# A change to a kernel

A Trainium2 kernel in Tile for eight cores. Each change is traced through the code before it is run; then its result is given, and at the end why.

## The inputs

From the reference program:

~~~python
kernel_name = 'mk_adaln_d2_jaxref_r8_f1f854'
~~~

The reference program's inputs, by name, type and shape, before any split over the cores:

~~~text
L0_attn_hidden_states: bfloat16 [2, 512, 512]
L0_attn_wq: bfloat16 [512, 512]
L0_attn_bq: bfloat16 [512]
L0_attn_wk: bfloat16 [512, 512]
L0_attn_bk: bfloat16 [512]
L0_attn_wv: bfloat16 [512, 512]
L0_attn_bv: bfloat16 [512]
L0_attn_wl: bfloat16 [512, 512]
L0_attn_bl: bfloat16 [512]
L0_ffn_base_w: bfloat16 [512, 512]
L0_ffn_base_b: bfloat16 [512]
L0_ffn_A: bfloat16 [64, 512]
L0_ffn_B: bfloat16 [16, 512, 64]
L0_ffn_router_w: bfloat16 [16, 512]
L0_c: bfloat16 [2, 512]
L0_wmod: bfloat16 [512, 3072]
L1_attn_w_qa: bfloat16 [512, 192]
L1_attn_g_qa: bfloat16 [192]
L1_attn_w_qb: bfloat16 [192, 6144]
L1_attn_w_kva: bfloat16 [512, 128]
L1_attn_g_kva: bfloat16 [64]
L1_attn_w_kvb: bfloat16 [64, 8192]
L1_attn_w_o: bfloat16 [4096, 512]
L1_ffn_W: bfloat16 [512, 512]
L1_ffn_lora_A: bfloat16 [32, 512]
L1_ffn_lora_B: bfloat16 [512, 32]
L1_ffn_magnitude: bfloat16 [512]
L1_c: bfloat16 [2, 512]
L1_wmod: bfloat16 [512, 3072]
~~~

## The kernel

This version passes the check below. Parts that the changes do not touch are left out, as marked.

~~~python
import numpy as np
import concourse.bass as bass
from concourse import mybir
BF = mybir.dt.bfloat16
F32 = mybir.dt.float32
ACT = mybir.ActivationFunctionType
ALU = mybir.AluOpType
AX = mybir.AxisListType.X
ALL8 = ("core_a", "core_b", "hbm")
def input_shard_spec():
    return {
        "L0_attn_hidden_states": ("core_a", ("core_b", "hbm"), None),
        "L0_wmod": (None, ALL8),
        "L1_wmod": (None, ALL8),
        "L0_attn_wq": (ALL8, None),
        "L0_attn_wk": (ALL8, None),
# ... lines 17 to 37 left out
        out[r, :, 0:64] = c
        out[r, :, 64:128] = s
        out[r, 0:64, 128:256] = c.T
        out[r, 64:128, 128:256] = c.T
        out[r, 0:64, 256:384] = s.T
        out[r, 64:128, 256:384] = s.T
    return out
def _consts():
    sele = np.zeros((16, 8, 128), np.float32)
    for i in range(8):
        for e2 in range(2):
            sele[2 * i + e2, i, 64 * e2 : 64 * e2 + 64] = 1.0
    return sele.reshape(16, 1024)
def kernel(tc, ins, outs):
    nc = tc.nc
    out = outs[0]
    from contextlib import ExitStack
    with ExitStack() as ctx:
        sb = ctx.enter_context(tc.sbuf_pool(name="sb", bufs=1))
        wk2 = ctx.enter_context(tc.sbuf_pool(name="wk2", bufs=2))
        wk4 = ctx.enter_context(tc.sbuf_pool(name="wk4", bufs=4))
        wk8 = ctx.enter_context(tc.sbuf_pool(name="wk8", bufs=8))
        pp = ctx.enter_context(tc.psum_pool(name="pp", bufs=1))
        TAGS = {
            "ln0xn": "lnxn", "ln1xn": "lnxn", "ln2xn": "lnxn", "ln3xn": "lnxn",
            "h0hf": "hf", "h1hf": "hf", "h0hi": "hi", "h1hi": "hi", "h2hi": "hi", "h3hi": "hi",
            "h0lo": "lo", "h1lo": "lo", "x4": "lo", "dg00": "dgA", "dg10": "dgA", "dg01": "dgB", "dg11": "dgB",
            "row00": "rowA", "row10": "rowA", "row01": "rowB", "row11": "rowB",
            "sS": "qz", "t4": "hf", "pT": "kz", "x2": "qT", "x3": "kT", "vz": "vz", "ctx_t": "vz", "cx": "vT",
            "kbd": "big", "L1W": "big", "wqk": "wqk", "effw": "wqk", "wvb": "wvb", "wsq": "wvb",
        }
        def T(shape, dt, name):
            return sb.tile(shape, dt, name=name, tag=TAGS.get(name, name))
        PB = {"A": 3, "B": 2, "O": 1, "T": 1, "Z": 1}
# ... lines 72 to 97 stand in the diff
        wm = [T([128, 4, 384], BF, f"wm{l}") for l in range(2)]
# ... lines 99 to 110 stand in the diff
        for i, n in enumerate(["L0_attn_bq", "L0_attn_bk", "L0_attn_bv", "L0_ffn_base_b"]):
            sp(out=brow[i : i + 1, :], in_=ins[n][:].rearrange("(o n) -> o n", o=1))
        idf = T([128, 128], F32, "idf")
        idb = T([128, 128], BF, "idb")
        zz = T([128, 512], BF, "zz")
        nhalf = T([128, 1], F32, "nhalf")
        phalf = T([128, 1], F32, "phalf")
        qz = T([128, 32, 32], F32, "qz")
        kz = T([128, 32, 32], F32, "kz")
        kbd = T([128, 4, 1024], F32, "kbd")
        vbd = T([128, 4, 17, 32], F32, "vbd")
        warm = T([128, 1], F32, "warm")
        nc.gpsimd.memset(idf[:], 0.0)
        nc.gpsimd.affine_select(out=idf[:], in_=idf[:], compare_op=ALU.not_equal, fill=1.0, base=0, pattern=[[-1, 128]], channel_multiplier=1)
        nc.vector.memset(zz[:], 0.0)
        nc.vector.tensor_copy(out=idb[:], in_=idf[:])
        nc.vector.memset(nhalf[:], -0.5)
        nc.vector.memset(phalf[:], 0.5)
        nc.scalar.activation(out=warm[:], in_=phalf[:], func=ACT.Exp)
# ... lines 130 to 136 stand in the diff
        cst_d = nc.inline_tensor(_consts(), name="cst_tab")
        cst = T([16, 1024], BF, "cst")
        def dummy(n):
# ... lines 140 to 152 stand in the diff
        for a in range(4):
# ... lines 154 to 160 stand in the diff
        nc.vector.tensor_tensor(out=csf[:], in0=psc[:, 0:16], in1=ce[:], op=ALU.mult)
        cshl = T([128, 2, 2, 4, 2], BF, "cshl")
        csv = csf[:].rearrange("p (a l b) -> p l a b", a=4, l=2)
        vcopy(out=cshl[:, :, 0, :, :], in_=csv)
        nc.vector.tensor_tensor(out=cshl[:, :, 1, :, :], in0=csv, in1=cshl[:, :, 0, :, :], op=ALU.subtract)
        def layernorm_a(xin, name, dt):
            st = T([128, 6], F32, name + "st")
            nc.vector.bn_stats(out=st[:], in_=xin[:])
            mv = T([128, 2], F32, name + "mv")
            nc.vector.bn_aggr(out=mv[:], in_=st[:])
            rs = T([128, 1], F32, name + "rs")
            nc.vector.tensor_scalar_add(rs[:], mv[:, 1:2], 1e-5)
            nc.gpsimd.tensor_tensor(out=rs[:], in0=rs[:], in1=nhalf[:], op=ALU.pow)
            return xin, mv, rs, name, dt
        def layernorm_b(t):
            xin, mv, rs, name, dt = t
            xn = T([128, 512], dt, name + "xn")
            nc.vector.tensor_scalar(out=xn[:], in0=xin[:], scalar1=mv[:, 0:1], scalar2=rs[:, 0:1], op0=ALU.subtract, op1=ALU.mult)
            return xn
        def layernorm(xin, name, dt):
            return layernorm_b(layernorm_a(xin, name, dt))
        def mod_send(l):
            sm = T([128, 6], F32, f"s_mod{l}")
            ps = P("A")
            for j in range(3):
                for a in range(4):
                    for n in range(2):
                        nc.tensor.matmul(
                            ps[:, 2 * j : 2 * j + 2],
                            lhsT=wm[l][:, a, 128 * j : 128 * j + 128],
                            rhs=cshl[:, l, n, a, :],
                            start=(a == 0 and n == 0),
                            stop=(a == 3 and n == 1),
                        )
# ... lines 195 to 205 stand in the diff
        vcopy(out=wB[0:1, 0, 0:6], in_=s_mod0[0:1, :])
        sp(out=wB[:], in_=ins["L0_ffn_B"][:, :, :].rearrange("e o r -> o e r"))
        wAR = T([80, 512], BF, "wAR")
        sp(out=wAR[0:64, :], in_=ins["L0_ffn_A"][:, :])
        sp(out=wAR[64:80, :], in_=ins["L0_ffn_router_w"][:, :])
        sp(out=wqb0[:], in_=ins["L1_attn_w_qb"][0:128, :])
        sp(out=wqb1[:], in_=ins["L1_attn_w_qb"][128:192, :])
        wkvb = T([64, 4, 256], BF, "wkvb")
        sp(out=wkvb[:], in_=ins["L1_attn_w_kvb"][:, :].rearrange("r (h d) -> r h d", h=4))
        wo = T([128, 4, 512], BF, "wo")
        sp(out=wo[:], in_=ins["L1_attn_w_o"][:, :].rearrange("(h p) n -> p h n", p=128))
        sp(out=wm[1][:], in_=ins["L1_wmod"][:, :].rearrange("(a p) n -> p a n", p=128))
        wW = T([64, 512], BF, "wW")
        sp(out=wW[:], in_=ins["L1_ffn_W"][:, :])
        lA = T([32, 512], BF, "lA")
        sp(out=lA[:], in_=ins["L1_ffn_lora_A"][:, :])
        lB = T([64, 32], BF, "lB")
        sp(out=lB[:], in_=ins["L1_ffn_lora_B"][:, :])
        magb = T([64, 1], BF, "magb")
        sp(out=magb[:], in_=ins["L1_ffn_magnitude"][:].rearrange("(p o) -> p o", o=1))
        wlat = T([128, 4, 320], BF, "wlat")
        sp(out=wlat[:, :, 0:128], in_=ins["L1_attn_w_kva"][:, :].rearrange("(a p) n -> p a n", p=128))
        sp(out=wlat[:, :, 128:320], in_=ins["L1_attn_w_qa"][:, :].rearrange("(a p) n -> p a n", p=128))
        gqb = T([128, 2], BF, "gqb")
        gq_d = ins["L1_attn_g_qa"][:].rearrange("(p o) -> p o", o=1)
        sp(out=gqb[:, 0:1], in_=gq_d[0:128, :])
        sp(out=gqb[0:64, 1:2], in_=gq_d[128:192, :])
        sp(out=gqb[64:128, 1:2], in_=gq_d[128:192, :])
# ... lines 234 to 242 stand in the diff
        nc.gpsimd.dma_start(out=rope[:], in_=rope_d[bass.ds(pid_g, 1), :, :].rearrange("a p n -> (a p) n"))
        nc.gpsimd.dma_start(out=cst[:], in_=cst_d[:, :])
        dummy(4)
        def mod_recv(l):
            m = T([128, 24], F32, f"m{l}")
            src = r_mod[l][:].rearrange("p r (j b) -> p (r j) b", j=3)
            vcopy(out=m[:].rearrange("p (k o) -> p k o", o=1), in_=src[:, :, bass.ds(bsel, 1)])
            mv = m[:].rearrange("p (h v a) -> p h v a", h=2, v=3)
            nc.vector.tensor_scalar_add(mv[:, :, 1, :], mv[:, :, 1, :], 1.0)
            return m
        def mod_gates(l, m):
            mv = m[:].rearrange("p (h v a) -> p h v a", h=2, v=3)
            g = T([128, 2, 4], F32, f"g{l}")
            sg = T([128, 2, 4], F32, f"sg{l}")
            ghl = T([128, 2, 2, 4], BF, f"ghl{l}")
            nc.vector.tensor_scalar(out=sg[:], in0=mv[:, :, 2, :], scalar1=0.0, scalar2=2.0, op0=ALU.is_ge, op1=ALU.mult)
            nc.vector.scalar_tensor_tensor(out=g[:], in0=mv[:, :, 2, :], scalar=-1.0, in1=mv[:, :, 2, :], op0=ALU.mult, op1=ALU.max)
            nc.vector.tensor_scalar_max(g[:], g[:], 0.25)
            nc.vector.scalar_tensor_tensor(out=g[:], in0=sg[:], scalar=-1.0, in1=g[:], op0=ALU.add, op1=ALU.mult)
            vcopy(out=ghl[:, 0, :, :], in_=g[:])
            nc.vector.tensor_tensor(out=ghl[:, 1, :, :], in0=g[:], in1=ghl[:, 0, :, :], op=ALU.subtract)
            return ghl
        def mod_rows(l, ghl):
            rows = []
            for h in range(2):
                ps = P("A")
                for a in range(4):
                    for n in range(2):
                        nc.tensor.matmul(
                            ps[:, 128 * a : 128 * a + 128],
                            lhsT=ghl[:, n, h, a : a + 1].to_broadcast([128, 128]),
                            rhs=idb[:],
                            start=(n == 0),
                            stop=(n == 1),
                        )
                row = T([128, 512], F32, f"row{l}{h}")
                acopy(out=row[:], in_=ps[:])
                rows.append(row)
            return rows
        def transpose_mod(xn, m, half, name, split, dum=0):
            pss = [P("A", F32 if split else BF) for _ in range(2)]
            hi = T([128, 512], BF, name + "hi")
            lo = T([128, 512], BF, name + "lo") if split else None
            hf = T([128, 512], F32, name + "hf") if split else hi
            for a in (0, 2, 1, 3):
                nc.tensor.transpose(pss[a // 2][:, 128 * (a % 2) : 128 * (a % 2) + 128], xn[:, 128 * a : 128 * a + 128], idf[:] if split else idb[:])
            if dum:
                dummy(dum)
            for a in (0, 2, 1, 3):
                s = slice(128 * a, 128 * a + 128)
                o = 12 * half + a
                i_ = pss[a // 2][:, 128 * (a % 2) : 128 * (a % 2) + 128]
                if a < 2:
                    nc.vector.tensor_scalar(out=hf[:, s], in0=i_, scalar1=m[:, o + 4 : o + 5], scalar2=m[:, o : o + 1], op0=ALU.mult, op1=ALU.add)
                else:
                    nc.scalar.activation(out=hf[:, s], in_=i_, func=ACT.Identity, scale=m[:, o + 4 : o + 5], bias=m[:, o : o + 1])
            if split:
                for s, e_ in ((slice(0, 256), vcopy), (slice(256, 512), acopy)):
                    e_(out=hi[:, s], in_=hf[:, s])
                    nc.vector.tensor_tensor(out=lo[:, s], in0=hf[:, s], in1=hi[:, s], op=ALU.subtract)
            return hi, lo
        m0 = mod_recv(0)
        hT, hTl = transpose_mod(xn0, m0, 0, "h0", True, 4)
        hTp = T([128, 512], BF, "hTp")
        hTlp = T([128, 512], BF, "hTlp")
        for a in range(4):
            s = slice(128 * a, 128 * a + 128)
            for d_, s_ in ((hTp, hT), (hTlp, hTl)):
                gcopy(out=d_[:, s].rearrange("p (c g j) -> p c g j", c=4, g=8), in_=s_[:, s].rearrange("p (j g c) -> p c g j", j=4, g=8))
# ... lines 312 to 324 stand in the diff
        nc.vector.transpose(out=kT[:], in_=kz[:].rearrange("p h d -> p (h d)"))
        psq = qkv(0, False)
        nc.scalar.mul(qz[:, :, 0:16], psq[:].rearrange("p (h d) -> p h d", h=32), 0.25)
        for j in range(4):
            s = slice(32 * j, 32 * j + 32)
            (vcopy, acopy, gcopy, vcopy)[j](out=kbd[s, j, :], in_=kT[s, :])
        s_q = T([128, 1152], BF, "s_q")
        wv0 = wqb0[:].rearrange("p (h n) -> p h n", h=4)
        wv1 = wqb1[:].rearrange("p (h n) -> p h n", h=4)
        q0 = s_q[:, 256:768].rearrange("p (k h n) -> p k h n", k=2, h=4)
        gcopy(out=q0[:, 0, :, :], in_=wv0[:, :, 128:192])
        gcopy(out=q0[:, 1, :, 0:32], in_=wv0[:, :, 160:192])
        gcopy(out=q0[:, 1, :, 32:64], in_=wv0[:, :, 128:160])
        for pr in range(2):
            q1 = s_q[64 * pr : 64 * pr + 64, 896:1152].rearrange("p (k h n) -> p k h n", k=2, h=2)
            w = wv1[:, 2 * pr : 2 * pr + 2, :]
            gcopy(out=q1[:, 0, :, :], in_=w[:, :, 128:192])
            gcopy(out=q1[:, 1, :, 0:32], in_=w[:, :, 160:192])
            gcopy(out=q1[:, 1, :, 32:64], in_=w[:, :, 128:160])
        qT = T([128, 1024], F32, "qT")
        nc.vector.transpose(out=qT[:], in_=qz[:].rearrange("p h d -> p (h d)"))
        psv = qkv(2, True)
        vz = T([128, 16, 32], F32, "vz")
# ... lines 348 to 353 stand in the diff
        qTv = qT[:].rearrange("p (h n) -> p n h", h=32)
        kbv = kbd[:].rearrange("p j (t n) -> p n j t", t=32)
        for hf_ in range(2):
            ps = P("A")
            for g in range(4):
                for c in range(4):
                    n = (hf_ * 4 + g) * 4 + c
                    nc.tensor.matmul(
                        ps[32 * c : 32 * c + 32, 128 * g : 128 * g + 128],
                        lhsT=qTv[:, n, :],
                        rhs=kbv[:, n, :, :],
                        start=True,
                        stop=True,
                        tile_position=(0, 32 * c),
                    )
            s = slice(512 * hf_, 512 * hf_ + 512)
            mx = nmx[:, 16 * hf_ : 16 * hf_ + 16]
            psv3 = ps[:].rearrange("p (g t) -> p g t", t=32)
            nc.vector.reduce_max(out=mx, in_=psv3, axis=AX)
            nc.vector.tensor_tensor(
# ... lines 374 to 382 stand in the diff
        for i in range(8):
            nc.tensor.transpose(ps[:, 64 * i : 64 * i + 64], wB[:, 2 * i : 2 * i + 2, :].rearrange("p e r -> p (e r)"), idb[0:64, 0:64])
        acopy(out=s_B[:].rearrange("p a n -> p (a n)"), in_=ps[:, 0:512])
        bcast(r_B, s_B)
        for hf_ in range(2):
            s = slice(512 * hf_, 512 * hf_ + 512)
            nc.vector.transpose(out=pT[:, s], in_=sS[:, s])
        pTv = pT[:].rearrange("p (g j h) -> p g j h", g=8, j=4)
        cx = T([128, 16, 32], F32, "cx")
        rec = T([128, 32], F32, "rec")
        vbv = vbd[:].rearrange("p c d n -> p n c d")
        for hf_ in range(2):
            ps = P("A")
            for g in range(4):
                for j in range(4):
                    nc.tensor.matmul(
                        ps[32 * j : 32 * j + 32, 68 * g : 68 * g + 68],
                        lhsT=pTv[:, hf_ * 4 + g, j, :],
                        rhs=vbv[:, (hf_ * 4 + g) * 4 + j, :, :],
                        start=True,
                        stop=True,
                        tile_position=(0, 32 * j),
                    )
            pv = ps[:, 0:272].rearrange("p (n d) -> p n d", d=17)
            rc = rec[:, 16 * hf_ : 16 * hf_ + 16]
            nc.vector.reciprocal(rc.unsqueeze(2), pv[:, :, 16:17])
            nc.vector.tensor_tensor(
                out=cx[:, :, 16 * hf_ : 16 * hf_ + 16].rearrange("p d n -> p n d"),
                in0=pv[:, :, 0:16],
                in1=rc.unsqueeze(2).to_broadcast([128, 16, 16]),
                op=ALU.mult,
            )
        ctx_t = T([128, 512], F32, "ctx_t")
        nc.vector.transpose(out=ctx_t[:].rearrange("p (h d) -> p d h", d=16), in_=cx[:])
        x1 = T([128, 512], F32, "x1")
        nc.vector.tensor_tensor(out=ctx_t[:], in0=ctx_t[:], in1=ga0[:], op=ALU.mult)
        nc.vector.tensor_tensor(out=x1[:], in0=ctx_t[:], in1=x0[:], op=ALU.add)
        ART = T([128, 4, 144], BF, "ART")
        ps = P("B", BF)
        for a in range(4):
            nc.tensor.transpose(ps[:, 80 * a : 80 * a + 80], wAR[:, 128 * a : 128 * a + 128], idb[0:80, 0:80])
        pv = ps[:, 0:320].rearrange("p (a n) -> p a n", a=4)
        acopy(out=ART[:, :, 0:64], in_=pv[:, :, 0:64])
        acopy(out=ART[:, :, 64:144], in_=pv[:, :, 0:80])
# ... lines 427 to 430 left out
        for hp in range(2):
            ps = P("B", BF)
            for h2 in range(2):
                h = 2 * hp + h2
                o = 320 * h2
                nc.tensor.transpose(ps[:, o : o + 128], wqb0[:, 192 * h : 192 * h + 128], idb[:])
                nc.tensor.transpose(ps[:, o + 128 : o + 192], wqb1[:, 192 * h : 192 * h + 128], idb[0:64, 0:64])
                nc.tensor.transpose(ps[:, o + 192 : o + 256], wkvb[:, h, 0:128], idb[0:64, 0:64])
                nc.tensor.transpose(ps[:, o + 256 : o + 320], wkvb[:, h, 128:256], idb[0:64, 0:64])
            pv = ps[:, 0:640].rearrange("p (h n) -> p h n", h=2)
            acopy(out=wT1[:, 2 * hp : 2 * hp + 2, :], in_=pv[:, :, 0:192])
            acopy(out=wkT[:, 2 * hp : 2 * hp + 2, :], in_=pv[:, :, 192:256])
            acopy(out=wvT[:, 2 * hp : 2 * hp + 2, :], in_=pv[:, :, 256:320])
        ps = P("B")
        for h in range(4):
            nc.tensor.matmul(ps[:, 64 * h : 64 * h + 64], lhsT=wT1[:, h, 0:128], rhs=wkT[:, h, :], start=True, stop=True)
        acopy(out=s_q[:, 0:256], in_=ps[:, 0:256])
        ps = P("B")
        for h in range(4):
            pr = h // 2
            nc.tensor.matmul(
                ps[64 * pr : 64 * pr + 64, 64 * (h % 2) : 64 * (h % 2) + 64],
                lhsT=wT1[:, h, 128:192],
                rhs=wkT[:, h, :],
                start=True,
                stop=True,
                tile_position=(0, 64 * pr),
            )
        acopy(out=s_q[:, 768:896], in_=ps[:, 0:128])
        bcast(r_q, s_q)
        s_o = T([128, 2, 512], BF, "s_o")
        for pr in range(2):
            ps = P("B")
            for h2 in range(2):
                h = 2 * pr + h2
                nc.tensor.matmul(ps[64 * h2 : 64 * h2 + 64, :], lhsT=wvT[:, h, :], rhs=wo[:, h, :], start=True, stop=True, tile_position=(0, 64 * h2))
# ... lines 467 to 488 stand in the diff
            nc.tensor.matmul(psl[:, 0:16], lhsT=h1[:, 128 * a : 128 * a + 128], rhs=ART[:, a, 128:144], start=(a == 0), stop=False)
        for a in range(4):
            nc.tensor.matmul(psr[:, 0:128], lhsT=ART[:, a, 0:128], rhs=h1[:, 128 * a : 128 * a + 128], start=(a == 0), stop=(a == 3))
        for a in range(4):
            nc.tensor.matmul(psl[:, 0:16], lhsT=h1l[:, 128 * a : 128 * a + 128], rhs=ART[:, a, 128:144], start=False, stop=(a == 3))
        resT = T([128, 128], BF, "resT")
        acopy(out=resT[:], in_=psr[:, 0:128])
# ... lines 496 to 508 stand in the diff
        nc.vector.max(out=mx8[:], in_=lg[:])
        nm1 = T([128, 1], F32, "nm1")
        nc.vector.tensor_scalar_mul(nm1[:], mx8[:, 0:1], -1.0)
        le = T([128, 16], F32, "le")
        lsum = T([128, 1], F32, "lsum")
        nc.scalar.activation(out=le[:], in_=lg[:], func=ACT.Exp, bias=nm1[:, 0:1], accum_out=lsum[:])
        em = T([128, 16], F32, "em")
        nc.vector.scalar_tensor_tensor(out=em[:], in0=lg[:], scalar=mx8[:, 1:2], in1=le[:], op0=ALU.is_ge, op1=ALU.mult)
        den = T([128, 1], F32, "den")
        nc.vector.reduce_sum(out=den[:], in_=em[:], axis=AX)
        nc.vector.scalar_tensor_tensor(out=den[:], in0=lsum[:], scalar=1e-6, in1=den[:], op0=ALU.mult, op1=ALU.add)
# ... lines 520 to 526 stand in the diff
        nc.tensor.transpose(pst[0:16, 0:128], comb[:], idb[:])
        combT = T([16, 128], BF, "combT")
        vcopy(out=combT[:], in_=pst[0:16, 0:128])
        zT = T([128, 8, 128], BF, "zT")
        sele = cst[:].rearrange("p (i n) -> p i n", i=8)
        for hf_ in range(2):
            ps = P("A")
            for i in range(4):
                nc.tensor.matmul(ps[:, 128 * i : 128 * i + 128], lhsT=sele[:, 4 * hf_ + i, :], rhs=combT[:], start=True, stop=True)
            nc.vector.tensor_tensor(
                out=zT[:, 4 * hf_ : 4 * hf_ + 4, :],
                in0=ps[:].rearrange("p (i n) -> p i n", i=4),
                in1=resT[:].unsqueeze(1).to_broadcast([128, 4, 128]),
                op=ALU.mult,
            )
        for i in range(8):
            nc.tensor.matmul(psf[:], lhsT=zT[:, i, :], rhs=r_B[:, :, i, :], start=False, stop=(i == 7))
        x2 = T([128, 512], F32, "x2")
        nc.vector.tensor_tensor(out=x2[:], in0=psf[:], in1=gb0[:], op=ALU.mult)
        nc.vector.tensor_tensor(out=x2[:], in0=x2[:], in1=x1[:], op=ALU.add)
# ... lines 547 to 562 stand in the diff
            nc.scalar.activation(out=sq[:], in_=ps[:, 0:n], func=ACT.Square, accum_out=ss[:])
            nc.gpsimd.tensor_tensor(out=ss[:], in0=ss[:], in1=phalf[:], op=ALU.pow)
            return ss
# ... lines 566 to 573 stand in the diff
        kr2 = T([128, 64], F32, "kr2")
# ... lines 575 to 644 stand in the diff
            nm = wk8.tile([128, 1], F32, name="nm")
            nc.vector.tensor_reduce(out=nm[:], in_=ps[:], axis=AX, op=ALU.max, negate=True)
            S_[h] = ps
            nm_[h] = nm
        def st_e(h):
            p = wk4.tile([128, 512], BF, name="pn")
            nc.scalar.activation(out=p[:], in_=S_[h][:], func=ACT.Exp, bias=nm_[h][:, 0:1])
            Pn[h] = p
        def st_t(h):
            if h % 2 == 0:
                ptp[h // 2] = P("B", BF)
            pt = ptp[h // 2]
            for kt in range(4):
                o = 512 * (h % 2) + 128 * kt
                nc.tensor.transpose(pt[:, o : o + 128], Pn[h][:, 128 * kt : 128 * kt + 128], idb[:])
        def st_ev(p):
            t = wk4.tile([128, 8, 128], BF, name="PT")
            (vcopy, acopy)[p % 2](out=t[:].rearrange("p a n -> p (a n)"), in_=ptp[p][:])
            PT[p] = t
        def st_pv(p):
            g = p // 2
            if p % 2 == 0:
                pos[g] = P("O")
            for h2 in range(2):
                o = 65 * (2 * (p % 2) + h2)
                for kt in range(4):
                    nc.tensor.matmul(pos[g][:, o : o + 65], lhsT=PT[p][:, 4 * h2 + kt, :], rhs=kvo[:, kt, 128:193], start=(kt == 0), stop=(kt == 3))
        def st_norm(g):
            pov = pos[g][:, 0:260].rearrange("p (h d) -> p h d", d=65)
            orc = wk2.tile([128, 4], F32, name="orc")
            nc.vector.reciprocal(orc[:].unsqueeze(2), pov[:, :, 64:65])
            on = wk2.tile([128, 4, 64], BF, name="on")
            nc.vector.tensor_tensor(out=on[:], in0=pov[:, :, 0:64], in1=orc[:].unsqueeze(2).to_broadcast([128, 4, 64]), op=ALU.mult)
            ons[g] = on
        def st_ot(g):
# ... lines 680 to 693 stand in the diff
            if 0 <= h < NH:
                st_t(h)
                if h % 2 == 1:
# ... lines 697 to 714 stand in the diff
        xn3 = layernorm(x3, "ln3", BF)
# ... lines 716 to 722 stand in the diff
            s = slice(256 * hf_, 256 * hf_ + 256)
            for a in range(4):
                nc.tensor.matmul(ps[:, 0:256], lhsT=h3T[:, 128 * a : 128 * a + 128], rhs=r_W[:, 4 * hf_ : 4 * hf_ + 4, a, :], start=(a == 0), stop=(a == 3))
            nc.vector.tensor_tensor(out=t4[:, s], in0=ps[:, 0:256], in1=gb1[:, s], op=ALU.mult)
            nc.vector.tensor_tensor(out=x4[:, s], in0=t4[:, s], in1=x3[:, s], op=ALU.add)
# ... lines 728 to 732 stand in the diff
~~~

## The check

Each version is built for the chip and then run in the instruction-level simulator with its race detector on. The run must end, and the outputs must be finite and agree with the reference within bounds. A version can fail by a data race, a semaphore race, a deadlock, NaN or inf, wrong values, a read of memory that it has not written, or a refusal by the build. The simulator fills memory that was never written with NaN and refuses most reads of bytes that still belong to an earlier tile. Tile gives a tile its slot at its first write; tiles of one tag take their slots in the order in which the code first writes them, while other ready work may be reordered; a deadlock over slots is found when the kernel is built. The race detector takes semaphore waits and drains, with what follows from them, as order. Queue order serves between TensorE's matmuls and transposes, except in the row-tile case below; on another engine it does not order a compute instruction's write after an earlier compute instruction's read, whatever the distance. It also counts as data races, when nothing orders them, two engines on one PSUM bank and 32-partition quadrant, reads included; two matmuls from different row tiles of one tiling mode into one bank and quadrant; and two Pool instructions in which different Q7 cores both read or both write the same 16 partitions, the cores being counted from each operand's start partition. A wait on an engine's compute instruction covers its earlier compute instructions. Most reads of SBUF or PSUM bytes last written under another tensor's name are refused, padding included.

## Change 1, to the kernel above

~~~diff
--- before.py
+++ after.py
@@ -72,26 +72,27 @@
         def P(tag, dt=F32):
             return pp.tile([128, 512] if dt is F32 else [128, 1024], dt, name="ps" + tag, tag=tag, bufs=PB[tag])
         r_mod = [T([128, 8, 6], F32, f"r_mod{l}") for l in range(2)]
-        r_qk = T([128, 8, 4, 128], BF, "r_qk")
-        r_vb = T([128, 8, 4, 128], BF, "r_vb")
+        r_qk = T([128, 2, 8, 4, 64], BF, "r_qk")
+        r_vb = T([128, 2, 8, 4, 64], BF, "r_vb")
         r_B = T([128, 8, 8, 64], BF, "r_B")
         r_W = T([128, 8, 4, 64], BF, "r_W")
         r_q = T([128, 8, 1152], BF, "r_q")
         r_o = T([128, 8, 2, 512], BF, "r_o")
         r_kv = T([128, 8, 194], BF, "r_kv")
-        r_out = r_qk
+        r_out = r_qk[:].rearrange("p t r a n -> p (t r a n)").rearrange("p (r n) -> p r n", r=8)
         shared = r_mod + [r_qk, r_vb, r_B, r_W, r_q, r_o, r_kv]
         cc = ctx.enter_context(
-            tc.collective(replica_groups=[list(range(8))], shared_outs=[t[:] for t in shared], sems=11)
+            tc.collective(replica_groups=[list(range(8))], shared_outs=[t[:] for t in shared], sems=13)
         )
         nsem = [0]
         def bcast(dst, src):
             s = cc.sems[nsem[0]]
             nsem[0] += 1
+            dst = dst if isinstance(dst, bass.AP) else dst[:]
             nd = len(dst.shape) - 2
             f = " ".join("abcd"[:nd])
-            inc = cc.remote_dma_broadcast_einops(dst[:], src[:], remote_sem=s, repeat=f"R p {f} -> S p R {f}")
-            cc.wait_inc(s, inc, acquire=[dst[:]])
+            inc = cc.remote_dma_broadcast_einops(dst, src[:], remote_sem=s, repeat=f"R p {f} -> S p R {f}")
+            cc.wait_inc(s, inc, acquire=[dst])
         ctx.enter_context(tc.manual_schedule())
         c4 = T([4, 512], BF, "c4")
         wqk = T([128, 512], BF, "wqk")
@@ -99,12 +100,12 @@
         x0 = T([128, 512], BF, "x0")
         wvb = T([128, 512], BF, "wvb")
         sp = nc.sync.dma_start
-        nc.scalar.dma_start(out=wqk[0:64, :], in_=ins["L0_attn_wq"][:, :])
-        sp(out=c4[0:2, :], in_=ins["L0_c"][:, :])
-        nc.scalar.dma_start(out=wqk[64:128, :], in_=ins["L0_attn_wk"][:, :])
-        sp(out=c4[2:4, :], in_=ins["L1_c"][:, :])
+        nc.scalar.dma_start(out=c4[0:2, :], in_=ins["L0_c"][:, :])
+        nc.scalar.dma_start(out=c4[2:4, :], in_=ins["L1_c"][:, :])
         sp(out=wm[0][:], in_=ins["L0_wmod"][:, :].rearrange("(a p) n -> p a n", p=128))
+        sp(out=wqk[0:64, :], in_=ins["L0_attn_wk"][:, :])
         sp(out=x0[:], in_=ins["L0_attn_hidden_states"][0, :, :])
+        sp(out=wqk[64:128, :], in_=ins["L0_attn_wq"][:, :])
         sp(out=wvb[0:64, :], in_=ins["L0_attn_wv"][:, :])
         sp(out=wvb[64:128, :], in_=ins["L0_ffn_base_w"][:, :])
         brow = T([4, 512], BF, "brow")
@@ -130,7 +131,7 @@
         pid_g = nc.gpsimd.partition_id()
         pid_v = nc.vector.partition_id()
         bsel = pid_v // 4
-        nc.vector.memset(kbd[:, 0:2, :], 0.0)
+        nc.vector.memset(qz[:, :, 16:32], 0.0)
         nc.gpsimd.memset(kbd[:, 2:4, :], 0.0)
         rope_d = nc.inline_tensor(_rope_tables(), name="rope_tab")
         rope = T([128, 384], F32, "rope")
@@ -140,13 +141,17 @@
             ps = P("O")
             for _ in range(n):
                 nc.tensor.matmul(ps[:], lhsT=idb[:], rhs=zz[:], start=True, stop=True)
-        def transpose_shard(src, name, ev):
-            dst = T([128, 4, 128], BF, name)
+        def transpose_shard(src, names, evs):
             ps = P("B", BF)
             for a in range(4):
                 nc.tensor.transpose(ps[:, 128 * a : 128 * a + 128], src[:, 128 * a : 128 * a + 128], idb[:])
-            ev(out=dst[:].rearrange("p a n -> p (a n)"), in_=ps[:, 0:512])
-            return dst
+            pv = ps[:, 0:512].rearrange("p (a t n) -> p a t n", a=4, t=2)
+            res = []
+            for t, ev in enumerate(evs):
+                dst = T([128, 4, 64], BF, names[t])
+                ev(out=dst[:], in_=pv[:, :, t, :])
+                res.append(dst)
+            return res
         vcopy, acopy, gcopy = nc.vector.tensor_copy, nc.scalar.copy, nc.gpsimd.tensor_copy
         dummy(3)
         psc = P("A", BF)
@@ -154,7 +159,7 @@
             nc.tensor.transpose(psc[:, 4 * a : 4 * a + 4], c4[:, 128 * a : 128 * a + 128], idb[0:4, 0:4])
         ce = T([128, 16], F32, "ce")
         nc.scalar.activation(out=ce[:], in_=psc[:, 0:16], func=ACT.Exp, scale=-1.0)
-        s_qk = transpose_shard(wqk, "s_qk", acopy)
+        s_k, s_q0 = transpose_shard(wqk, ("s_k", "s_q0"), (acopy, acopy))
         nc.vector.tensor_scalar_add(ce[:], ce[:], 1.0)
         nc.vector.reciprocal(ce[:], ce[:])
         csf = T([128, 16], F32, "csf")
@@ -195,11 +200,11 @@
             vcopy(out=sm[:], in_=ps[:, 0:6])
             bcast(r_mod[l], sm)
             return sm
-        dummy(0)
         xn0 = layernorm_a(x0, "ln0", F32)
         s_mod0 = mod_send(0)
-        bcast(r_qk, s_qk)
-        s_vb = transpose_shard(wvb, "s_vb", acopy)
+        bcast(r_qk[:, 0], s_k)
+        bcast(r_qk[:, 1], s_q0)
+        s_v, s_b = transpose_shard(wvb, ("s_v", "s_b"), (acopy, acopy))
         wB = T([64, 16, 64], BF, "wB")
         wqb0 = T([128, 768], BF, "wqb0")
         wqb1 = T([64, 768], BF, "wqb1")
@@ -234,9 +239,9 @@
         gkv = T([128, 64], BF, "gkv")
         sp(out=gkv[:], in_=ins["L1_attn_g_kva"][:].rearrange("(o n) -> o n", o=1).to_broadcast([128, 64]))
         xn0 = layernorm_b(xn0)
-        nc.vector.memset(qz[:, :, 16:32], 0.0)
         nc.vector.memset(kz[:, :, 16:32], 0.0)
-        bcast(r_vb, s_vb)
+        bcast(r_vb[:, 0], s_v)
+        bcast(r_vb[:, 1], s_b)
         nc.gpsimd.memset(vbd[:], 0.0)
         for c in range(4):
             nc.gpsimd.memset(vbd[32 * c : 32 * c + 32, c, 16, :], 1.0)
@@ -312,13 +317,13 @@
         def qkv(i, perm):
             ps = P("B")
             nc.tensor.matmul(ps[:], lhsT=idb[0:4, i : i + 1].to_broadcast([4, 128]), rhs=brow[:], start=True, stop=False)
-            r = r_qk if i < 2 else r_vb
-            k = i % 2
+            r = (r_qk[:, 1], r_qk[:, 0], r_vb[:, 0])[i]
             for n, src in enumerate(((hTp, hTlp) if perm else (hT, hTl))):
                 for a in range(4):
-                    nc.tensor.matmul(ps[:], lhsT=src[:, 128 * a : 128 * a + 128], rhs=r[:, :, a, 64 * k : 64 * k + 64], start=False, stop=(n == 1 and a == 3))
+                    nc.tensor.matmul(ps[:], lhsT=src[:, 128 * a : 128 * a + 128], rhs=r[:, :, a, :], start=False, stop=(n == 1 and a == 3))
             return ps
         ghl0 = mod_gates(0, m0)
+        nc.vector.memset(kbd[:, 0:2, :], 0.0)
         psk = qkv(1, False)
         acopy(out=kz[:, :, 0:16], in_=psk[:].rearrange("p (h d) -> p h d", h=32))
         kT = T([128, 1024], F32, "kT")
@@ -348,6 +353,9 @@
         acopy(out=vz[:].rearrange("p d t -> p t d"), in_=psv[:].rearrange("p (t d) -> p t d", d=16))
         vT = T([128, 512], F32, "vT")
         nc.vector.transpose(out=vT[:], in_=vz[:].rearrange("p d t -> p (d t)"))
+        for c in range(4):
+            s = slice(32 * c, 32 * c + 32)
+            (gcopy, acopy, gcopy, acopy)[c](out=vbd[s, c, 0:16, :].rearrange("p d n -> p (d n)"), in_=vT[s, :])
         sS = T([128, 1024], F32, "sS")
         pT = T([128, 1024], F32, "pT")
         nmx = T([128, 32], F32, "nmx")
@@ -374,9 +382,6 @@
                 out=sS[:, s].rearrange("p (g t) -> p g t", t=32), in0=psv3, in1=mx.unsqueeze(2).to_broadcast([128, 16, 32]), op=ALU.subtract
             )
             nc.scalar.activation(out=sS[:, s], in_=sS[:, s], func=ACT.Exp)
-        for c in range(4):
-            s = slice(32 * c, 32 * c + 32)
-            (gcopy, acopy, gcopy, acopy)[c](out=vbd[s, c, 0:16, :].rearrange("p d n -> p (d n)"), in_=vT[s, :])
         ga0, gb0 = mod_rows(0, ghl0)
         s_B = T([128, 8, 64], BF, "s_B")
         ps = P("B", BF)
@@ -467,22 +472,9 @@
             acopy(out=s_o[:, pr, :], in_=ps[:])
         xn1 = layernorm_a(x1, "ln1", F32)
         bcast(r_o, s_o)
-        lBT = T([32, 64], BF, "lBT")
-        ps = P("B", BF)
-        nc.tensor.transpose(ps[0:32, 0:64], lB[:], idb[0:64, 0:64])
-        acopy(out=lBT[:], in_=ps[0:32, 0:64])
-        psW = P("B")
-        nc.tensor.matmul(psW[0:64, :], lhsT=lBT[:], rhs=lA[:], start=True, stop=False)
-        nc.tensor.matmul(psW[0:64, :], lhsT=idb[0:64, 0:64], rhs=wW[:], start=False, stop=True)
-        wsq = T([64, 512], BF, "wsq")
-        wss = T([64, 1], F32, "wss")
-        nc.scalar.activation(out=wsq[:], in_=psW[0:64, :], func=ACT.Square, accum_out=wss[:])
-        nc.gpsimd.tensor_tensor(out=wss[:], in0=wss[:], in1=nhalf[0:64, :], op=ALU.pow)
-        nc.gpsimd.tensor_tensor(out=wss[:], in0=wss[:], in1=magb[:], op=ALU.mult)
-        effw = T([64, 512], BF, "effw")
-        nc.scalar.mul(effw[:], psW[0:64, :], wss[:, 0:1])
         xn1 = layernorm_b(xn1)
         h1, h1l = transpose_mod(xn1, m0, 1, "h1", True)
+        dummy(4)
         psl = P("T")
         psr = P("B")
         for a in range(4):
@@ -496,13 +488,7 @@
         psf = P("Z")
         nc.tensor.matmul(psf[:], lhsT=idb[0:4, 3:4].to_broadcast([4, 128]), rhs=brow[:], start=True, stop=False)
         for a in range(4):
-            nc.tensor.matmul(psf[:], lhsT=h1[:, 128 * a : 128 * a + 128], rhs=r_vb[:, :, a, 64:128], start=False, stop=False)
-        s_W = T([128, 4, 64], BF, "s_W")
-        ps = P("B", BF)
-        for a in range(4):
-            nc.tensor.transpose(ps[:, 64 * a : 64 * a + 64], effw[:, 128 * a : 128 * a + 128], idb[0:64, 0:64])
-        acopy(out=s_W[:].rearrange("p a n -> p (a n)"), in_=ps[:, 0:256])
-        bcast(r_W, s_W)
+            nc.tensor.matmul(psf[:], lhsT=h1[:, 128 * a : 128 * a + 128], rhs=r_vb[:, 1, :, a, :], start=False, stop=False)
         lg = T([128, 16], F32, "lg")
         vcopy(out=lg[:], in_=psl[:, 0:16])
         mx8 = T([128, 8], F32, "mx8")
@@ -520,7 +506,7 @@
         nc.vector.reciprocal(den[:], den[:])
         comb = T([128, 16], BF, "comb")
         nc.vector.tensor_scalar(out=comb[:], in0=em[:], scalar1=den[:, 0:1], scalar2=0.5, op0=ALU.mult, op1=ALU.mult)
-        dummy(2)
+        dummy(4)
         m1 = mod_recv(1)
         ghl1 = mod_gates(1, m1)
         pst = P("T", BF)
@@ -547,16 +533,23 @@
         gq = T([128, 2], F32, "gq")
         xn2 = layernorm(x2, "ln2", BF)
         nc.vector.tensor_scalar_mul(gq[:], gqb[:], 192.0 ** -0.5)
-        dummy(6)
+        dummy(4)
         ga1, gb1 = mod_rows(1, ghl1)
+        lBT = T([32, 64], BF, "lBT")
+        ps = P("B", BF)
+        nc.tensor.transpose(ps[0:32, 0:64], lB[:], idb[0:64, 0:64])
+        acopy(out=lBT[:], in_=ps[0:32, 0:64])
+        psW = P("B")
+        nc.tensor.matmul(psW[0:64, :], lhsT=lBT[:], rhs=lA[:], start=True, stop=False)
+        nc.tensor.matmul(psW[0:64, :], lhsT=idb[0:64, 0:64], rhs=wW[:], start=False, stop=True)
+        wsq = T([64, 512], BF, "wsq")
+        wss = T([64, 1], F32, "wss")
+        nc.scalar.activation(out=wsq[:], in_=psW[0:64, :], func=ACT.Square, accum_out=wss[:])
+        nc.gpsimd.tensor_tensor(out=wss[:], in0=wss[:], in1=nhalf[0:64, :], op=ALU.pow)
+        nc.gpsimd.tensor_tensor(out=wss[:], in0=wss[:], in1=magb[:], op=ALU.mult)
+        effw = T([64, 512], BF, "effw")
+        nc.scalar.mul(effw[:], psW[0:64, :], wss[:, 0:1])
         h2T, _ = transpose_mod(xn2, m1, 0, "h2", False)
-        pkv = P("B")
-        for a in range(4):
-            nc.tensor.matmul(pkv[:, 0:128], lhsT=h2T[:, 128 * a : 128 * a + 128], rhs=wlat[:, a, 0:128], start=(a == 0), stop=(a == 3))
-        pq = P("B")
-        for a in range(4):
-            nc.tensor.matmul(pq[:, 0:192], lhsT=h2T[:, 128 * a : 128 * a + 128], rhs=wlat[:, a, 128:320], start=(a == 0), stop=(a == 3))
-        dummy(3)
         def rms_sq(ps, n, name):
             sq = T([128, n], BF, name + "sq")
             ss = T([128, 1], F32, name + "ss")
@@ -566,8 +559,15 @@
         def rms_inv(ss, n):
             nc.vector.tensor_scalar(out=ss[:], in0=ss[:], scalar1=float(n) ** -0.5, scalar2=1e-6, op0=ALU.mult, op1=ALU.add)
             nc.vector.reciprocal(ss[:], ss[:])
+        pq = P("B")
+        for a in range(4):
+            nc.tensor.matmul(pq[:, 0:192], lhsT=h2T[:, 128 * a : 128 * a + 128], rhs=wlat[:, a, 128:320], start=(a == 0), stop=(a == 3))
+        pkv = P("B")
+        for a in range(4):
+            nc.tensor.matmul(pkv[:, 0:128], lhsT=h2T[:, 128 * a : 128 * a + 128], rhs=wlat[:, a, 0:128], start=(a == 0), stop=(a == 3))
+        dummy(6)
+        qri = rms_sq(pq, 192, "qri")
         kri = rms_sq(pkv, 64, "kri")
-        qri = rms_sq(pq, 192, "qri")
         kvn = T([128, 128], BF, "kvn")
         s_kv = T([128, 194], BF, "s_kv")
         kr1 = T([128, 64], F32, "kr1")
@@ -575,70 +575,80 @@
         nc.vector.tensor_tensor(out=kr1[:], in0=pkv[:, 64:128], in1=rope[:, 0:64], op=ALU.mult)
         nc.vector.tensor_tensor(out=kr2[:, 0:32], in0=pkv[:, 96:128], in1=rope[:, 64:96], op=ALU.mult)
         nc.vector.tensor_tensor(out=kr2[:, 32:64], in0=pkv[:, 64:96], in1=rope[:, 96:128], op=ALU.mult)
-        nc.vector.tensor_tensor(out=kvn[:, 64:128], in0=kr1[:], in1=kr2[:], op=ALU.add)
-        rms_inv(kri, 64)
-        nc.vector.scalar_tensor_tensor(out=kvn[:, 0:64], in0=pkv[:, 0:64], scalar=kri[:, 0:1], in1=gkv[:], op0=ALU.mult, op1=ALU.mult)
-        pst = P("T", BF)
-        nc.tensor.transpose(pst[:, 0:128], kvn[:], idb[:])
         rms_inv(qri, 192)
         qcn = T([128, 256], BF, "qcn")
         nc.vector.tensor_scalar(out=qcn[:, 0:192], in0=pq[:, 0:192], scalar1=qri[:, 0:1], scalar2=None, op0=ALU.mult)
-        acopy(out=s_kv[:, 0:128], in_=pst[:, 0:128])
-        acopy(out=s_kv[:, 128:192], in_=kvn[:, 0:64])
-        nc.scalar.activation(out=s_kv[:, 192:194], in_=kvn[:, 0:2], func=ACT.Identity, scale=0.0, bias=1.0)
-        bcast(r_kv, s_kv)
         vcopy(out=qcn[:, 192:256], in_=qcn[:, 128:192])
         pst = P("T", BF)
         for i in range(2):
             nc.tensor.transpose(pst[:, 128 * i : 128 * i + 128], qcn[:, 128 * i : 128 * i + 128], idb[:])
-        dummy(2)
+        nc.vector.tensor_tensor(out=kvn[:, 64:128], in0=kr1[:], in1=kr2[:], op=ALU.add)
         qcT = T([128, 2, 128], BF, "qcT")
         for i in range(2):
             nc.vector.tensor_scalar(out=qcT[:, i, :], in0=pst[:, 128 * i : 128 * i + 128], scalar1=gq[:, i : i + 1], scalar2=None, op0=ALU.mult)
+        rms_inv(kri, 64)
+        nc.vector.scalar_tensor_tensor(out=kvn[:, 0:64], in0=pkv[:, 0:64], scalar=kri[:, 0:1], in1=gkv[:], op0=ALU.mult, op1=ALU.mult)
+        acopy(out=s_kv[:, 128:192], in_=kvn[:, 0:64])
+        nc.scalar.activation(out=s_kv[:, 192:194], in_=kvn[:, 0:2], func=ACT.Identity, scale=0.0, bias=1.0)
         cosT = rope[:, 128:256].unsqueeze(1).to_broadcast([128, 4, 128])
         sinT = rope[:, 256:384].unsqueeze(1).to_broadcast([128, 4, 128])
         L1W = T([128, 32, 128], BF, "L1W")
         QT = [L1W[:, 16 * i : 16 * i + 16, :] for i in range(2)]
-        for i in range(2):
-            banks = {}
-            for kind, tags in ((1, "BB"), (2, "AA"), (0, "AT")):
-                bk = banks[kind] = [P(t) for t in tags]
-                c1 = 768 + 128 * kind
-                for pr in range(2):
-                    c0 = 256 * kind + 128 * pr
-                    for r in range(4):
-                        nc.tensor.matmul(bk[pr][:, 128 * r : 128 * r + 128], lhsT=r_q[:, 4 * i + r, c0 : c0 + 128], rhs=qcT[:, 0, :], start=(r == 0), stop=False)
+        banks, t12 = {}, {}
+        def q_mm(i, kind, prs, tags):
+            c1 = 768 + 128 * kind
+            for pr, tag in zip(prs, tags):
+                banks[i, kind, pr] = P(tag)
+                c0 = 256 * kind + 128 * pr
                 for r in range(4):
-                    for pr in range(2):
-                        s = slice(64 * pr, 64 * pr + 64)
-                        nc.tensor.matmul(
-                            bk[pr][:, 128 * r : 128 * r + 128],
-                            lhsT=r_q[s, 4 * i + r, c1 : c1 + 128],
-                            rhs=qcT[s, 1, :],
-                            start=False,
-                            stop=(r == 3),
-                            tile_position=(64 * pr, 0),
-                        )
+                    nc.tensor.matmul(banks[i, kind, pr][:, 128 * r : 128 * r + 128], lhsT=r_q[:, 4 * i + r, c0 : c0 + 128], rhs=qcT[:, 0, :], start=(r == 0), stop=False)
+            for r in range(4):
+                for pr in prs:
+                    s = slice(64 * pr, 64 * pr + 64)
+                    nc.tensor.matmul(
+                        banks[i, kind, pr][:, 128 * r : 128 * r + 128],
+                        lhsT=r_q[s, 4 * i + r, c1 : c1 + 128],
+                        rhs=qcT[s, 1, :],
+                        start=False,
+                        stop=(r == 3),
+                        tile_position=(64 * pr, 0),
+                    )
+        def q_ev(i, kind, pr):
+            bv = banks[i, kind, pr][:].rearrange("p (r n) -> p r n", r=4)
             qv = QT[i].rearrange("p (r q h) n -> p r q h n", r=4, q=2)
-            t12 = {}
-            for kind, tab in ((1, cosT), (2, sinT)):
-                for pr in range(2):
-                    t = wk4.tile([128, 4, 128], BF, name="t12")
-                    nc.vector.tensor_tensor(out=t[:], in0=banks[kind][pr][:].rearrange("p (r n) -> p r n", r=4), in1=tab, op=ALU.mult)
-                    t12[kind, pr] = t
-            for pr in range(2):
-                av = banks[0][pr][:].rearrange("p (r n) -> p r n", r=4)
+            if kind:
+                t = wk4.tile([128, 4, 128], BF, name="t12")
+                nc.vector.tensor_tensor(out=t[:], in0=bv, in1=(cosT, sinT)[kind - 1], op=ALU.mult)
+                t12[kind, pr] = t
+            else:
                 for h2 in range(2):
-                    s = slice(64 * h2, 64 * h2 + 64)
-                    acopy(out=qv[0:64, :, pr, h2, :], in_=av[s, :, :])
-                    (nc.vector, nc.gpsimd)[h2].tensor_tensor(out=qv[64:128, :, pr, h2, :], in0=t12[1, pr][s], in1=t12[2, pr][s], op=ALU.add)
-            if i == 0:
-                kvo = T([128, 4, 194], BF, "kvo")
-                vcopy(out=kvo[:], in_=r_kv[:].rearrange("p (b r) n -> p b r n", b=2)[:, bass.ds(bsel, 1), :, :].rearrange("p b r n -> p (b r) n"))
+                    acopy(out=qv[0:64, :, pr, h2, :], in_=bv[64 * h2 : 64 * h2 + 64, :, :])
+        def q_add(i, pr, engs):
+            qv = QT[i].rearrange("p (r q h) n -> p r q h n", r=4, q=2)
+            for h2 in range(2):
+                s = slice(64 * h2, 64 * h2 + 64)
+                engs[h2].tensor_tensor(out=qv[64:128, :, pr, h2, :], in0=t12[1, pr][s], in1=t12[2, pr][s], op=ALU.add)
+        q_mm(0, 1, (0, 1), "BB")
+        pst = P("T", BF)
+        nc.tensor.transpose(pst[:, 0:128], kvn[:], idb[:])
+        acopy(out=s_kv[:, 0:128], in_=pst[:, 0:128])
+        bcast(r_kv, s_kv)
+        q_mm(0, 2, (0, 1), "AA")
+        q_mm(0, 0, (0, 1), "AT")
+        q_ev(0, 1, 0)
+        q_ev(0, 2, 0)
+        q_add(0, 0, (nc.vector, nc.gpsimd))
+        q_ev(0, 1, 1)
+        q_ev(0, 2, 1)
+        q_add(0, 1, (nc.vector, nc.gpsimd))
+        q_ev(0, 0, 0)
+        q_ev(0, 0, 1)
+        kvo = T([128, 4, 194], BF, "kvo")
+        vcopy(out=kvo[:], in_=r_kv[:].rearrange("p (b r) n -> p b r n", b=2)[:, bass.ds(bsel, 1), :, :].rearrange("p b r n -> p (b r) n"))
         psy = P("Z")
         KTv = kvo[:, :, 0:128]
         NH = 32
-        S_, nm_, Pn, PT, pos, ons, oTs, ptp = {}, {}, {}, {}, {}, {}, {}, {}
+        S_, nm_, Pn, PT, pos, ons, oTs, ptp, otp = {}, {}, {}, {}, {}, {}, {}, {}, {}
         def st_s(h):
             ps = P("A")
             nc.tensor.matmul(ps[:], lhsT=QT[h // 16][:, h % 16, :], rhs=KTv, start=True, stop=True)
@@ -680,14 +690,17 @@
             pst = P("T", BF)
             for pr in range(2):
                 nc.tensor.transpose(pst[:, 128 * pr : 128 * pr + 128], ons[g][:, 2 * pr : 2 * pr + 2, :].rearrange("p h d -> p (h d)"), idb[:])
+            otp[g] = pst
+        def st_oc(g):
             oT = wk2.tile([128, 2, 128], BF, name="oT")
-            acopy(out=oT[:].rearrange("p a n -> p (a n)"), in_=pst[:, 0:256])
+            acopy(out=oT[:].rearrange("p a n -> p (a n)"), in_=otp[g][:, 0:256])
             oTs[g] = oT
         def st_out(g):
             for pr in range(2):
                 k = 2 * g + pr
                 nc.tensor.matmul(psy[:], lhsT=oTs[g][:, pr, :], rhs=r_o[:, g, pr, :], start=(k == 0), stop=(k == 15))
-        for k in range(NH + 12):
+        units = {2: (1, 0), 4: (2, 0), 6: (1, 1), 8: (2, 1), 10: (0, 0), 12: (0, 1)}
+        for k in range(NH + 13):
             if k < NH:
                 st_s(k)
             h = k - 3
@@ -697,18 +710,28 @@
                     st_ev(h // 2)
             if k < NH:
                 st_e(k)
-            h = k - 7
+            h = k - 9
             if 0 <= h < NH and h % 4 == 3:
                 st_norm(h // 4)
-            h = k - 6
+            if k in units:
+                kind, pr = units[k]
+                q_mm(1, kind, (pr,), "A")
+                q_ev(1, kind, pr)
+                if kind == 2:
+                    q_add(1, pr, (nc.gpsimd, nc.gpsimd))
+            h = k - 7
             if 0 <= h < NH and h % 2 == 1:
                 st_pv(h // 2)
-            h = k - 9
+            h = k - 10
             if 0 <= h < NH and h % 4 == 3:
                 st_ot(h // 4)
-            h = k - 10
+            h = k - 11
+            if 0 <= h < NH and h % 4 == 3:
+                st_oc(h // 4)
+            h = k - 12
             if 0 <= h < NH and h % 4 == 3:
                 st_out(h // 4)
+        dummy(8)
         x3 = T([128, 512], F32, "x3")
         nc.vector.tensor_tensor(out=x3[:], in0=psy[:], in1=ga1[:], op=ALU.mult)
         nc.vector.tensor_tensor(out=x3[:], in0=x3[:], in1=x2[:], op=ALU.add)
@@ -716,7 +739,7 @@
         h3T, _ = transpose_mod(xn3, m1, 1, "h3", False)
         t4 = T([128, 512], F32, "t4")
         x4 = T([128, 512], BF, "x4")
-        ro = r_out[:].rearrange("p r a n -> p r (a n)")
+        ro = r_out
         od = out[:, :, :].rearrange("b s n -> (b s) n").rearrange("(r p) n -> p r n", p=128)
         for hf_ in range(2):
             ps = P("B")
@@ -728,5 +751,5 @@
             k = cc.sems[nsem[0]]
             nsem[0] += 1
             inc = cc.remote_dma_broadcast_einops(ro[:, :, s], x4[:, s], remote_sem=k, repeat="R p f -> S p R f")
-            cc.wait_inc(k, inc, acquire=[r_out[:]])
+            cc.wait_inc(k, inc, acquire=[ro[:, :, s]])
             sp(out=od[:, :, s], in_=ro[:, :, s])
~~~

### Trace

1. Hunks in diff order.
- Receive tiles: `r_qk` and `r_vb` become `[128, 2, 8, 4, 64]`; `r_out` becomes a flat view of `r_qk`; `sems=11` becomes `sems=13`; `bcast` accepts an AP.
- Loads: `c4` goes on the ACT queue; `wqk` holds wk in rows 0:64 and wq in rows 64:128.
- The `qz` memset comes earlier and the `kbd[:, 0:2]` memset later.
- `transpose_shard` yields two tiles; `s_k`, `s_q0`, `s_v`, `s_b` are sent in four broadcasts.
- `qkv` reads the new halves; the `vbd` copies come earlier.
- The `lBT`/`psW`/`effw` block leaves the place after `bcast(r_o, s_o)`.
- The block `s_W`, its transposes and `bcast(r_W, s_W)` leave the place after `psf`.
- Dummy counts change; the `effw` block is inserted after `mod_rows(1, ghl1)`.
- `pq` comes before `pkv`; the q path is split into `q_mm`, `q_ev`, `q_add`; i = 1 runs inside the head loop through `units`.
- `st_oc` is split off; loop lags change; the final `acquire` narrows to `ro[:, :, s]`.

2. Shapes of the receive tiles. `r_qk[:, 0]` is [128, 8, 4, 64], so `nd` = 2 and the pattern is "R p a b -> S p R a b", matching `s_k` [128, 4, 64]. Per partition, 2·8·4·64 = 4096 elements, and `r_out` regroups them as 8·512 = 4096. The size is as before (8·4·128 = 4096). This closes.

3. Do q and k get swapped? `wqk[0:64]` is wk, so t = 0 is `s_k`, sent to `r_qk[:, 0]`. `qkv(1)` picks `r_qk[:, 0]` and `qkv(0)` picks `r_qk[:, 1]`. For v, `wvb[0:64]` is wv, giving `s_v` in `r_vb[:, 0]`, which `qkv(2)` takes; the base weight is read from `r_vb[:, 1, :, a, :]`. All agree.

4. Memsets. `qz[:, :, 16:32]` is set before `qz[:, :, 0:16]` is filled and transposed. `kbd[:, 0:2, :]` is now set just before `qkv(1)`, still ahead of the diagonal copies `kbd[s, j, :]` in program order, and Tile tracks the overlap. The `vbd` copies stand after `vT` is transposed and after both `vbd` memsets. No fault.

5. Semaphore count. Before: two `r_mod`, then `r_qk`, `r_vb`, `r_B`, `r_q`, `r_o`, `r_W`, `r_kv` make 9, plus 2 for the output, 11. That equals the old constant. After, with `r_qk` and `r_vb` each sent twice, it should be 11 + 2 = 13, which equals the new constant only if `r_W` is still sent. Listing the calls in the new text: `bcast(r_mod[l], sm)` for two layers (2), `r_qk` (4), `r_vb` (6), `r_B` (7), `r_q` (8), `r_o` (9), `r_kv` (10), output (12). One is missing.

6. Is `bcast(r_W, s_W)` re-added somewhere? The inserted block after `mod_rows(1, ghl1)` ends with `nc.scalar.mul(effw[:], psW[0:64, :], wss[:, 0:1])` and goes directly to `h2T, _ = transpose_mod(...)`. The next hunk adds only `pq`, `pkv` and `dummy(6)`. The large hunk adds `bcast(r_kv, s_kv)` alone. The head loop adds `q_mm`, `q_ev`, `q_add` and `st_oc`, then `dummy(8)`. No added line names `s_W` or `r_W`.

7. Could an unprinted line hold it? Unprinted lines are common to both versions. Hunk offsets are consistent: -520/+506 is -14, -547/+533 is -14, -566/+559 is -7, -575/+575 is 0, -680/+690 is +10. No extra lines fit between hunks. The old count of 11 was already met by the calls counted in step 5, so an unprinted second `r_W` send would have exceeded it. Thus `effw` has no reader and `r_W` has no writer.

8. Who reads `r_W`? The tail keeps `rhs=r_W[:, 4 * hf_ : 4 * hf_ + 4, a, :]`. For hf_ = 0, a = 0 it reads slots 0 to 3 of [128, 8, 4, 64]; for hf_ = 1, a = 3, slots 4 to 7. `r_W` appears otherwise only in `shared_outs`, which declares it as a destination but puts no data there. Every byte read was never written on any core, under every schedule.

9. PSUM slots. `q_mm(0, 1, (0, 1), "BB")` needs `pq` and `pkv` free: their last readers, `qcn` and `kvn[:, 0:64]`, come earlier. The `kvn` transpose takes T after both `qcT` reads, and `q_mm(0, 0, (0, 1), "AT")` takes T after `acopy(out=s_kv[:, 0:128]...)`. In A, two kind-2 banks and one kind-0 bank fill three slots, all evacuated before `st_s(0)`. No cycle over slots.

10. Head loop. At k = 0 only `st_s(0)` and `st_e(0)` run. At k = 12, `st_norm(0)` (h = 3) reads O before `st_pv(2)` (h = 5) takes O again. `units[12]` finishes the last piece of `QT[1]`, first needed at k = 16. Group 7 (h = 31): pv at k = 38, norm at 40, `st_ot` at 41, `st_oc` at 42, `st_out` at 43, and the range ends at 44. `PT` holds about three live tiles in four slots; `t12` holds two per pair. All closes.

11. Row tiles and Pool. In `q_mm` with two prs, the 64-row matmuls on row tiles 0 and 64 write different banks; with one pr the 64-row matmuls have only one row position. In `q_add(1, pr, (gpsimd, gpsimd))` both outputs start at partition 64, so the same core writes each 16-partition group; the inputs start at 0 and 64 and cover disjoint partitions. The operands lie in SBUF, which the Trainium skill requires for GpSimd. No race found.

12. Output. The two broadcasts fill disjoint columns `s` of `ro`, and each wait acquires just the columns that the following DMA reads. This closes.

13. Weighing. Step 8 is certain: the final projection reads `r_W`, whose transfer was removed with its source `s_W`. Nothing in the other steps is met before it. The forecast is a read of never-written memory at the tail matmul, or its detection at build. NaN in the output is the same fault seen later, and is less likely as the first report because the read itself comes first.

Verdict before the run: it reads memory that it has not written, or goes out of bounds (chance of passing: 3 in 100).

### Result

The version read memory that it had not written, or went out of bounds.

~~~text
concourse.bass_interp.WorkerFailure: Worker process crashed during simulation: 1 (exit code 1), 2 (exit code 1), 3 (exit code 1), 4 (exit code 1), 5 (exit code 1), 6 (exit code 1), 7 (exit code 1), 8 (exit code 1)
Worker 1 raised RuntimeError: Attempt to read data for sbuf tensor r_W_114 (id: 11) accessed memory that's uninitialized
(The other workers' errors are in this exception's `raised`, and on stderr.)
~~~

## Trying a fix

Steps 5 to 8 already found this. The message's tensor `r_W_114` is the `r_W` of step 8, unwritten on workers 1 to 8. The repair must restore `s_W`, its transposes and `bcast(r_W, s_W)` after `effw`; after `transpose_mod(xn2, ...)` keeps the deferral.

~~~diff
--- before.py
+++ after.py
@@ -551,4 +551,10 @@
         nc.scalar.mul(effw[:], psW[0:64, :], wss[:, 0:1])
         h2T, _ = transpose_mod(xn2, m1, 0, "h2", False)
+        s_W = T([128, 4, 64], BF, "s_W")
+        ps = P("B", BF)
+        for a in range(4):
+            nc.tensor.transpose(ps[:, 64 * a : 64 * a + 64], effw[:, 128 * a : 128 * a + 128], idb[0:64, 0:64])
+        acopy(out=s_W[:].rearrange("p a n -> p (a n)"), in_=ps[:, 0:256])
+        bcast(r_W, s_W)
         def rms_sq(ps, n, name):
             sq = T([128, n], BF, name + "sq")
~~~

The send fills all eight slots of `r_W`, and its wait holds the tail matmuls. The calls now number 13, equal to `sems=13`. Tag B turns from `lBT`'s bank to `s_W`'s, then `pq` takes `psW`'s after `effw` and `pkv` takes `s_W`'s after the copy, so no slot cycle arises. `s_W` occupied SBUF before the change too. The remaining risk is a hidden race in the reordered query path or the split receive tiles. Chance of passing: 87 in 100.

The patched version passed the check.

The pass confirms that the send lost with `s_W` was the fault and that 13 sends fit `sems=13`; it was not run on a chip. It cures the fault without undoing the reordering, though the `pq` matmuls now queue behind transposes that wait for `effw`. By the code, directly after `effw` would serve too (not run).

## Why change 1 failed

The rule that decides, that a matmul's read of never-written memory fails, comes from the check and the message. Before the change `bcast(r_W, s_W)` filled the tile, and the `acquire` of its wait held the tail matmuls; `shared_outs` alone supplies neither. On a chip, by the code, the last projection would multiply by whatever bytes lie in `r_W` in place of the weights (not run).

The trace in hindsight. Steps 5 to 8 decided it, and their conclusion holds. Step 6 says that the hunk after `h2T` adds only `pq`, `pkv` and `dummy(6)`; it also adds `qri = rms_sq(pq, 192, "qri")`, which sends nothing. Step 13 left open "its detection at build"; the result settles that it came in simulation. The pass of the patched version, which keeps the same head loop and output waits, settles steps 10 and 12 for the simulator only. It puts one more tile of tag B before `pq` and leaves the order of tags B, A and T from `pq` on as it was, which bears out step 9. Step 11 compared the added Pool adds with each other and not with all their neighbours; the pass closes that for the detector, not for a chip. No step named a second fault, and none showed.

To carry over. When a change moves or deletes a block that feeds a send, count the broadcast calls against `sems=` and find, for each receive tile still read, the call that fills it.
